# A change to a kernel

A Trainium2 kernel in Tile. Each change is traced through the code before it is run; then its result is given, and at the end why.

## The inputs

The reference program's inputs, by name, type and shape:

~~~text
x: float32 [3327, 1024]
adj: float32 [3327, 3327]
L0_gnn_adj_scaling_factor: float32 []
L0_gnn_weight: float32 [1024, 1024]
L0_gnn_wgt_alpha: float32 []
L0_gnn_act_alpha: float32 []
L0_gnn_act_alpha2: float32 []
L1_gnn_W: float32 [8, 1024, 64]
L1_gnn_a1: float32 [8, 64]
L1_gnn_a2: float32 [8, 64]
L1_gnn_W1: float32 [256, 512]
L1_gnn_b1: float32 [256]
L1_gnn_W2: float32 [256, 256]
L1_gnn_b2: float32 [256]
L1_gnn_W3: float32 [512, 256]
L1_gnn_b3: float32 [512]
L1_gnn_W4: float32 [1024, 512]
L1_gnn_b4: float32 [1024]
~~~

## The kernel

This version passes the check below.

~~~python
from contextlib import ExitStack
import concourse.bass as bass
import concourse.tile as tile
from concourse import mybir
from concourse._compat import with_exitstack
from concourse.masks import make_identity
F32 = mybir.dt.float32
BF16 = mybir.dt.bfloat16
F32R = mybir.dt.float32r
U8 = mybir.dt.uint8
I8 = mybir.dt.int8
AF = mybir.ActivationFunctionType
ALU = mybir.AluOpType
AX = mybir.AxisListType
PSUM = bass.MemoryType.PSUM
DRAM = bass.MemoryType.DRAM
P = 128
N = 3327
T = (N + P - 1) // P
NP = T * P
TH = T // 2
F = 1024
KF = F // P
FC = F // 512
NH = 8
HD = 64
EMB = NH * HD
HC = HD + 1
HW = 4 * HC
NPAIR = NH // 2
D1, D2, D3 = 256, 256, 512
EPS = 1e-5
SLOPE = 0.2
ROUND = 12582912.0
QA = 15.0
QW = 7.0
SUBS = [range(0, 7), range(7, 13), range(13, 20), range(20, 26)]
PARTS = SUBS
GT = 2
def rows_of(t):
    return min(P, N - t * P)
def row_pieces(t):
    n = rows_of(t)
    m = n - n % 16
    return [r for r in (slice(0, m), slice(m, n)) if r.stop > r.start]
@with_exitstack
def two_layer_kernel(
    ctx: ExitStack,
    tc: tile.TileContext,
    x: bass.AP,
    adj: bass.AP,
    adj_t: bass.AP,
    asf: bass.AP,
    w0: bass.AP,
    wgt_alpha: bass.AP,
    act_alpha: bass.AP,
    act_alpha2: bass.AP,
    w_heads: bass.AP,
    a1: bass.AP,
    a2: bass.AP,
    w1t: bass.AP,
    b1: bass.AP,
    w2t: bass.AP,
    b2: bass.AP,
    w3t: bass.AP,
    b3: bass.AP,
    w4t: bass.AP,
    b4: bass.AP,
    out: bass.AP,
):
    nc = tc.nc
    const = ctx.enter_context(tc.tile_pool(name="const", bufs=1))
    dram = ctx.enter_context(tc.tile_pool(name="dram", bufs=1, space=DRAM))
    small = ctx.enter_context(tc.tile_pool(name="small", bufs=4))
    ident = const.tile([P, P], F32, name="ident")
    make_identity(nc, ident)
    ident_b = const.tile([P, P], BF16, name="ident_b")
    nc.vector.tensor_copy(ident_b, ident)
    ones = const.tile([P, P], F32, name="ones")
    nc.gpsimd.memset(ones, 1.0)
    x1_d = dram.tile([NP, F], F32, name="x1_d")
    mask_d = dram.tile([T, P, T, P], U8, name="mask_d")
    feat_d = dram.tile([T, NH, P, HW], F32, name="feat_d")
    dsum_d = dram.tile([T, NPAIR, P, HW], F32, name="dsum_d")
    src_d = [dram.tile([NH, len(sub) * P], F32, name=f"src_d{i}") for i, sub in enumerate(SUBS)]
    enc_d = dram.tile([NP, EMB], F32, name="enc_d")
    const.tile([P, 120], F32, name="gap")
    ndst = const.tile([P, T, NH], F32, name="ndst")
    ratio = const.tile([P, T, NH], F32, name="ratio")
    def reciprocal(t, name):
        r = const.tile([P, 1], F32, name=name)
        nc.vector.reciprocal(r, t)
        return r
    def scaled(t, c, name):
        r = const.tile([P, 1], F32, name=name)
        nc.vector.tensor_scalar(r, t, c, None, ALU.mult)
        return r
    def load_rows(dst, ap, t):
        if rows_of(t) < P:
            nc.vector.memset(dst, 0.0)
        for r in row_pieces(t):
            nc.sync.dma_start(dst[r], ap[t * P + r.start : t * P + r.stop, :])
    def inverse_std(var, n, eps, tag):
        v, s, r, q = (small.tile([P, n], F32, tag=tag + c, name=tag + c) for c in "vsrq")
        nc.vector.tensor_scalar(v, var, eps, None, ALU.add)
        nc.scalar.activation(s, v, AF.Sqrt)
        nc.vector.reciprocal(r, s)
        nc.vector.tensor_tensor(q, v, r, ALU.mult)
        nc.vector.tensor_tensor(q, q, s, ALU.add)
        nc.vector.tensor_scalar(q, q, 0.5, None, ALU.mult)
        nc.vector.reciprocal(r, q)
        return r
    def statistics(stats, src, ordered=False):
        for c in range(FC):
            ins = nc.vector.bn_stats(stats[:, c, :], src[:, c * 512 : (c + 1) * 512])
            if ordered:
                tc.keep_in_program_order(ins)
    def normalised(dst, src):
        stats = small.tile([P, FC, 6], F32, tag="stats", name="stats")
        statistics(stats, src)
        mv = small.tile([P, 2], F32, tag="mv", name="mv")
        nc.vector.bn_aggr(mv, stats.rearrange("p c s -> p (c s)"))
        r = inverse_std(mv[:, 1:2], 1, EPS, "ln")
        nc.vector.tensor_scalar(dst, src, mv[:, 0:1], r, ALU.subtract, ALU.mult)
    def normaliser(mv, n, eps, factor, tag):
        rs = inverse_std(mv[:, :, 1], n, eps, tag)
        nc.vector.tensor_scalar(rs, rs, factor, None, ALU.mult)
        nb = small.tile([P, n], F32, tag=f"{tag}n", name=f"{tag}n")
        nc.vector.scalar_tensor_tensor(nb, mv[:, :, 0], -1.0, rs, ALU.mult, ALU.mult)
        return rs, nb
    def large(stack, name, shape, dtype=F32):
        pool = tc.tile_pool(name=name, bufs=1, side="right", reuse_waits="tile")
        return stack.enter_context(pool).tile(shape, dtype, name=name)
    with tc.tile_pool(name="wh", bufs=1, reuse_waits="tile") as whp, tc.tile_pool(
        name="at", bufs=2, reuse_waits="tile"
    ) as atp, tc.tile_pool(name="mm", bufs=2, space=PSUM) as mm_ps:
        def adjacency(t, js, mk):
            nj = len(js)
            r = slice(js[0], js[0] + nj)
            at = atp.tile([P, 7, P], F32, tag="at", name="at", bufs=3)[:, :nj]
            nc.sync.dma_start(at, adj_t[t][:, r, :])
            hi = atp.tile([P, 7, P], F32R, tag="hi", name="hi")[:, :nj]
            ins = nc.scalar.copy(hi, at)
            if t == 0:
                tc.keep_in_program_order(ins)
            lo = atp.tile([P, 7, P], F32R, tag="lo", name="lo")[:, :nj]
            nc.vector.tensor_tensor(lo, at, hi.bitcast(F32), ALU.subtract)
            nc.vector.tensor_scalar(mk[:, r], at, 0.0, None, ALU.is_gt)
            if js is PARTS[-1]:
                if t == T - 1:
                    nc.vector.memset(mk[:, :, rows_of(t) :], 1)
                nc.gpsimd.dma_start(mask_d[t], mk)
            return hi, lo
        def adjacencies():
            for t in range(T):
                mk = atp.tile([P, T, P], U8, tag="mk", name="mk")
                for js in PARTS:
                    yield adjacency(t, js, mk)
        columns = adjacencies()
        row = const.tile([1, 4], F32, name="row")
        for i, ap in enumerate((asf, wgt_alpha, act_alpha, act_alpha2)):
            nc.gpsimd.dma_start(row[:, i : i + 1], ap.rearrange("(o d) -> o d", o=1))
        every = const.tile([P, 4], F32, name="every")
        row_ps = mm_ps.tile([P, F], F32, tag="mm", name="row_ps")
        nc.tensor.matmul(row_ps[:, :4], ones[:1], row, start=True, stop=True)
        nc.vector.tensor_copy(every, row_ps[:, :4])
        asf_t, wa_t, aa_t, aa2_t = (every[:, i : i + 1] for i in range(4))
        r_asf = reciprocal(asf_t, "r_asf")
        r_wa = reciprocal(wa_t, "r_wa")
        r_aa = reciprocal(aa_t, "r_aa")
        r_aa2 = reciprocal(aa2_t, "r_aa2")
        act_delta = scaled(aa_t, 1.0 / QA, "act_delta")
        wgt_delta = scaled(wa_t, 1.0 / QW, "wgt_delta")
        sup_delta = scaled(aa2_t, 1.0 / QA, "sup_delta")
        to_q = scaled(r_aa, QA, "to_q")
        to_w = scaled(r_wa, QW, "to_w")
        to_s = const.tile([P, 1], F32, name="to_s")
        nc.vector.tensor_tensor(to_s, act_delta, wgt_delta, ALU.mult)
        nc.vector.tensor_scalar(to_s, to_s, r_aa2, QA, ALU.mult, ALU.mult)
        w_life = ExitStack()
        w = large(w_life, "w", [P, KF, F])
        with tc.tile_pool(name="s1", bufs=2, reuse_waits="tile") as s1, tc.tile_pool(
            name="s1_tp", bufs=2, space=PSUM, reuse_waits="tile"
        ) as tp_ps:
            w_int = s1.tile([P, KF, F], BF16, name="w_int", bufs=1)
            w_stats = s1.tile([P, KF, FC, 6], F32, name="w_stats", bufs=1)
            def average(col, tag):
                ps = mm_ps.tile([P, F], F32, tag="mm", name=f"{tag}p")
                nc.tensor.matmul(ps[:, 0:1], ones, col, start=True, stop=True)
                r = small.tile([P, 1], F32, name=tag)
                nc.vector.tensor_scalar(r, ps[:, 0:1], 1.0 / P, None, ALU.mult)
                return r
            ready = {}
            def fetch(t0):
                xs = s1.tile([P, GT, F], F32, name="xs")
                mv = s1.tile([P, GT, 2], F32, name="mv")
                for q, t in enumerate(range(t0, t0 + GT)):
                    load_rows(xs[:, q], x, t)
                return xs, mv
            def measure(group, q, ordered=False):
                xs, mv = group
                stats = s1.tile([P, FC, 6], F32, name="stats1")
                statistics(stats, xs[:, q], ordered)
                nc.vector.bn_aggr(mv[:, q], stats.rearrange("p c s -> p (c s)"))
            def normalise(group, t0):
                xs, mv = group
                rs, nb = normaliser(mv, GT, EPS, to_q, "l0")
                for q in range(GT):
                    ready[t0 + q] = xs[:, q], rs[:, q : q + 1], nb[:, q : q + 1]
            def load(t0):
                group = fetch(t0)
                for q in range(GT):
                    measure(group, q)
                normalise(group, t0)
            def quantise(t):
                xs, rs, nb = ready.pop(t)
                xb = s1.tile([P, F], U8, name="xb")
                nc.scalar.activation(xb, xs, AF.Relu, bias=nb, scale=rs)
                xq = s1.tile([P, F], BF16, name="xq")
                nc.vector.tensor_scalar(xq, xb, QA, None, ALU.min)
                return xq
            def transposed(xq):
                tp = tp_ps.tile([P, KF, P], BF16, name="tp")
                for k in range(KF):
                    nc.tensor.transpose(tp[:, k, :], xq[:, k * P : (k + 1) * P], ident_b)
                xqt = s1.tile([P, KF, P], BF16, name="xqt")
                nc.scalar.copy(xqt, tp)
                return xqt
            load(0)
            for k in range(KF):
                nc.sync.dma_start(w[:, k, :], w0[k * P : (k + 1) * P, :])
            xqs = {t: quantise(t) for t in range(GT)}
            xqts = {t: transposed(xqs.pop(t)) for t in range(GT)}
            for k in range(KF):
                statistics(w_stats[:, k], w[:, k, :])
            w_mv = small.tile([P, 2], F32, name="w_mv")
            nc.vector.bn_aggr(w_mv, w_stats.rearrange("p k c s -> p (k c s)"))
            mean = average(w_mv[:, 0:1], "w_mean")
            dev = small.tile([P, 1], F32, name="w_dev")
            nc.vector.tensor_scalar(dev, w_mv[:, 0:1], mean, None, ALU.subtract)
            nc.vector.scalar_tensor_tensor(dev, dev, dev, w_mv[:, 1:2], ALU.mult, ALU.add)
            var = average(dev, "w_var")
            whole = small.tile([P, 1, 2], F32, name="whole")
            nc.vector.tensor_copy(whole[:, :, 0], mean)
            nc.vector.tensor_scalar(whole[:, :, 1], var, F * F / (F * F - 1.0), None, ALU.mult)
            w_rs, w_nb = normaliser(whole, 1, 0.0, to_w, "w")
            group = fetch(GT)
            for c in range(FC):
                r = slice(c * 512, (c + 1) * 512)
                for k in range(KF):
                    if c == 1 and k % 4 == 2:
                        measure(group, k // 4, ordered=True)
                    wb = s1.tile([P, F], I8, tag="sb", name="wb")[:, :512]
                    if k % 4 == 3:
                        nc.vector.tensor_scalar(wb, w[:, k, r], mean, w_rs, ALU.subtract, ALU.mult)
                    else:
                        nc.scalar.activation(wb, w[:, k, r], AF.Identity, bias=w_nb, scale=w_rs)
                    nc.vector.tensor_scalar(w_int[:, k, r], wb, QW, -QW, ALU.min, ALU.max)
            normalise(group, GT)
            w_life.close()
            supp = ExitStack()
            s_int = [large(supp, f"s_int{t}", [P, F], F32R) for t in reversed(range(T))][::-1]
            whead = whp.tile([P, KF, EMB], F32, name="whead")
            a1_t = whp.tile([P, EMB], F32, name="a1_t")
            a2_t = whp.tile([P, EMB], F32, name="a2_t")
            def product(t, mm, c):
                for k in range(KF):
                    nc.tensor.matmul(
                        mm[:, c * 512 : (c + 1) * 512],
                        xqts[t][:, k, :],
                        w_int[:, k, c * 512 : (c + 1) * 512],
                        start=(k == 0),
                        stop=(k == KF - 1),
                    )
            mms = {t: mm_ps.tile([P, F], F32, tag="mm", name="mm") for t in range(GT)}
            for c in range(FC):
                for t in range(GT):
                    product(t, mms[t], c)
            for t in range(T):
                if t % GT == 0 and 0 < t < T - GT:
                    load(t + GT)
                if t == GT:
                    nc.sync.dma_start(whead, w_heads.rearrange("(k p) e -> p k e", p=P))
                    nc.sync.dma_start(a1_t, a1.partition_broadcast(P))
                    nc.sync.dma_start(a2_t, a2.partition_broadcast(P))
                if t == T - 2:
                    part = next(columns)
                if t + GT < T:
                    xqs[t + GT] = quantise(t + GT)
                if GT <= t + 1 < T:
                    xqts[t + 1] = transposed(xqs.pop(t + 1))
                if t < GT:
                    mm = mms[t]
                else:
                    mm = mm_ps.tile([P, F], F32, tag="mm", name="mm")
                    for c in range(FC):
                        product(t, mm, c)
                del xqts[t]
                sb = s1.tile([P, F], U8, tag="sb", name="sb")
                nc.scalar.activation(sb, mm, AF.Relu, scale=to_s)
                nc.vector.tensor_scalar(s_int[t], sb, QA, None, ALU.min)
        with tc.tile_pool(name="s2", bufs=2, reuse_waits="tile") as s2, tc.tile_pool(
            name="s2_tp", bufs=2, space=PSUM, reuse_waits="tile"
        ) as tp_ps, tc.tile_pool(name="s2_wh", bufs=2, space=PSUM, reuse_waits="tile") as wh_ps:
            def heads(t, h):
                ht = s2.tile([P, KF, P], F32, name="ht", bufs=1)
                for g in range(KF // 4):
                    tp = tp_ps.tile([P, 4, P], F32, tag="tp2", name="tp2")
                    for q in range(4):
                        k = 4 * g + q
                        nc.tensor.transpose(tp[:, q, :], h[:, k * P : (k + 1) * P], ident)
                    nc.scalar.activation(ht[:, 4 * g : 4 * g + 4, :], tp, AF.Relu)
                whm = wh_ps.tile([P, EMB], F32, name="whm")
                for k in range(KF):
                    nc.tensor.matmul(whm, ht[:, k, :], whead[:, k, :], start=(k == 0), stop=(k == KF - 1))
                wht = s2.tile([P, EMB], F32, name="wht", bufs=1)
                nc.scalar.copy(wht, whm)
                src = small.tile([P, NH], F32, name="src")
                dst = small.tile([P, NH], F32, name="dst")
                for a_t, e in ((a1_t, src), (a2_t, dst)):
                    prod = s2.tile([P, EMB], F32, name="prod", bufs=1)
                    nc.vector.tensor_tensor(prod, wht, a_t, ALU.mult)
                    nc.vector.tensor_reduce(
                        e, prod.rearrange("p (h d) -> p h d", d=HD), AX.X, ALU.add
                    )
                nc.vector.tensor_scalar(ndst[:, t], dst, -1.0, None, ALU.mult)
                nc.scalar.activation(ratio[:, t], src, AF.Exp, scale=1.0 - SLOPE)
                sp = tp_ps.tile([P, 4, P], F32, tag="tp2", name="sp")
                nc.tensor.transpose(sp[:NH, 0, :], src, ident)
                srct = s2.tile([NH, P], F32, name="srct")
                nc.scalar.copy(srct, sp[:NH, 0, :])
                for sub, d in zip(SUBS, src_d):
                    if t in sub:
                        nc.gpsimd.dma_start(d[:, (t - sub[0]) * P : (t - sub[0] + 1) * P], srct)
                ft = s2.tile([P, NH, 2, HC], F32, name="ft", bufs=1)
                wh3 = wht.rearrange("p (h d) -> p h d", d=HD)
                for q, slope in enumerate((1.0, SLOPE)):
                    nc.scalar.activation(ft[:, :, q, HD], dst, AF.Exp, scale=slope)
                    nc.vector.tensor_tensor(
                        ft[:, :, q, :HD], wh3, ft[:, :, q, HD:].to_broadcast([P, NH, HD]), ALU.mult
                    )
                fw = s2.tile([P, NH, 2, 2 * HC], F32R, name="fw", bufs=1)
                f2 = ft.rearrange("p h q c -> p h (q c)")
                nc.scalar.copy(fw[:, :, 0], f2)
                nc.vector.tensor_tensor(fw[:, :, 1], f2, fw[:, :, 0].bitcast(F32), ALU.subtract)
                dw = s2.tile([P, NPAIR, 2, 2, HC], F32R, name="dw", bufs=1)
                for q in range(2):
                    nc.scalar.copy(
                        dw[:, :, q],
                        fw[:, :, q, HC:].bitcast(F32).rearrange("p (g e) c -> p g e c", e=2),
                    )
                nc.gpsimd.dma_start(
                    feat_d[t].rearrange("h p c -> p h c"),
                    fw.bitcast(F32).rearrange("p h q c -> p h (q c)"),
                )
                nc.gpsimd.dma_start(
                    dsum_d[t].rearrange("g p c -> p g c"),
                    dw.bitcast(F32).rearrange("p g q e c -> p g (q e c)"),
                )
            before = None
            for t in range(T):
                xt = s2.tile([P, F], F32, name="xt2")
                load_rows(xt, x, t)
                mm = mm_ps.tile([P, F], F32, tag="mm", name="mm2")
                for js in PARTS:
                    hi, lo = part
                    part = next(columns, None)
                    for q, j in enumerate(js):
                        for which in (hi, lo):
                            for c in range(FC):
                                nc.tensor.matmul(
                                    mm[:, c * 512 : (c + 1) * 512],
                                    which[:, q, :],
                                    s_int[j][:, c * 512 : (c + 1) * 512],
                                    start=(j == 0 and which is hi),
                                    stop=(j == T - 1 and which is lo),
                                )
                y = s2.tile([P, F], F32, name="y")
                nc.scalar.activation(y, mm, AF.Copy, scale=r_asf)
                nc.vector.tensor_scalar(y, y, asf_t, sup_delta, ALU.mult, ALU.mult)
                nc.vector.tensor_tensor(xt, xt, y, ALU.add)
                nc.gpsimd.dma_start(x1_d[t * P : (t + 1) * P, :], xt)
                normalised(y, xt)
                if before is not None:
                    heads(*before)
                before = (t, y)
            heads(*before)
    supp.close()
    halves = [(SUBS[0], SUBS[1]), (SUBS[2], SUBS[3])]
    units = [(c, g) for c in range(2) for g in range(NPAIR)]
    attends = [(c, g, e, si) for c, g in units for e in range(2) for si in range(2)]
    STEPS = 4 * T
    EDGE = 13 * T
    START = T - 2
    FRONT = 4
    LATE = 2 * T + START
    wide = ctx.enter_context(ExitStack())
    xs = large(wide, "xs", [P, 7, 2, 2 * HC])
    masks = [None, large(wide, "mask1", [P, 6, T, P], U8)]
    early = ExitStack()
    dw = large(early, "dw", [P, T, HW], F32R)
    f_even = large(early, "f_even", [P, T, HW], F32R)
    masks[0] = large(early, "mask0", [P, 7, T, P], U8)
    with tc.tile_pool(name="f1", bufs=1, reuse_waits="tile") as f1p, tc.tile_pool(
        name="sel", bufs=4, reuse_waits="tile"
    ) as selp, tc.tile_pool(name="srow", bufs=2, reuse_waits="tile") as srowp, tc.tile_pool(name="mf", bufs=2, reuse_waits="tile") as mfp, tc.tile_pool(
        name="md", bufs=2, reuse_waits="tile"
    ) as mdp, tc.tile_pool(name="s3", bufs=1, reuse_waits="tile") as s3, tc.tile_pool(
        name="s3_acc", bufs=7, space=PSUM, reuse_waits="tile"
    ) as acc_ps, tc.tile_pool(name="s3_m", bufs=1, space=PSUM, reuse_waits="tile") as m_ps:
        f_odd = f1p.tile([P, T, HW], F32R, name="f_odd")
        def load_features(dst, ap, h, pieces):
            for js in pieces:
                r = slice(js[0], js[-1] + 1)
                nc.sync.dma_start(dst[:, r].bitcast(F32), ap[r, h].rearrange("t p c -> p t c"))
        def load_mask(si, sub):
            for b, t in enumerate(sub):
                nc.sync.dma_start(masks[si][:, b], mask_d[t])
        def load_src(i):
            c, g, e, si = attends[i]
            nb = len(halves[c][si])
            srow = srowp.tile([P, 7, P], F32, name="srow")
            nc.sync.dma_start(
                srow[:, :nb].rearrange("p b i -> p (b i)"),
                src_d[2 * c + si][2 * g + e].partition_broadcast(P),
            )
            return srow
        def all_edges():
            for u, (c, g) in enumerate(units):
                blocks = [t for sub in halves[c] for t in sub]
                resident = u == 0 or units[u - 1][0] == c
                md = mdp.tile([P, 13, 2 * HC], F32, tag="md", name="md")
                mds.append(md)
                def mask_of(i):
                    if resident:
                        return masks[0][:, i] if i < 7 else masks[1][:, i - 7]
                    mask = s3.tile([P, T, P], U8, tag="mask1", name="mask1", bufs=2)
                    nc.sync.dma_start(mask, mask_d[blocks[i]])
                    return mask
                upcoming = mask_of(0)
                for i in range(len(blocks)):
                    mask = upcoming
                    if i + 1 < len(blocks):
                        upcoming = mask_of(i + 1)
                    ps = m_ps.tile([P, 512], F32, tag="mps", name="mps")[:, :HW]
                    for j in range(T):
                        if j % TH == 0:
                            mf = mfp.tile([P, TH, P], F32R, tag="mf", name="mf")
                            nc.scalar.copy(mf, mask[:, j : j + TH, :])
                        nc.tensor.matmul(ps, mf[:, j % TH, :], dw[:, j, :], start=(j == 0), stop=(j == T - 1))
                        if j == T - 1:
                            if i in (0, 7):
                                part = mdp.tile([P, 7, 2, 2 * HC], F32, tag="part", name="part", bufs=1)
                            nc.scalar.copy(part[:, i % 7], ps.rearrange("p (q c) -> p q c", q=2))
                            if i in (6, 12):
                                r = slice(i - i % 7, i + 1)
                                n = i % 7 + 1
                                nc.vector.tensor_tensor(md[:, r], part[:, :n, 0], part[:, :n, 1], ALU.add)
                        yield
        def edge_steps(n):
            if n < START:
                return min(n, START)
            if n < LATE:
                return START + (EDGE - START) * (n - START) // (LATE - START)
            u, m = divmod(n - LATE, STEPS)
            if u == len(units) - 1:
                return EDGE * len(units)
            first = min(T, max(0, (m - 6) * 2))
            return EDGE * (u + 1) + first + (EDGE - T) * max(0, m - 19) // (STEPS - 19)
        mds = []
        late = None
        edges = all_edges()
        done = 0
        def close(h, sub, su, md):
            nb = len(sub)
            up, dn = su[:, :nb, 0], su[:, :nb, 1]
            for b, t in enumerate(sub):
                nc.scalar.activation(up[:, b], up[:, b], AF.Copy, scale=ratio[:, t, h : h + 1])
            nc.vector.tensor_tensor(dn, md, dn, ALU.subtract)
            nc.vector.tensor_tensor(up, up, dn, ALU.add)
            rs = small.tile([P, 7, 1], F32, tag="rs", name="rs")
            nc.vector.reciprocal(rs[:, :nb], up[:, :, HD:])
            ht = s3.tile([P, 7, HD], F32, tag="ht3", name="ht3", bufs=2)
            for b in range(nb):
                nc.scalar.activation(ht[:, b], up[:, b, :HD], AF.Copy, scale=rs[:, b])
            ex = s3.tile([P, 7, HD], F32, tag="ex", name="ex")
            nc.scalar.activation(ex[:, :nb], ht[:, :nb], AF.Relu, scale=-1.0)
            nc.scalar.activation(ex[:, :nb], ex[:, :nb], AF.Exp, scale=-1.0)
            nc.vector.scalar_tensor_tensor(ht[:, :nb], ex[:, :nb], -1.0, ht[:, :nb], ALU.add, ALU.max)
            nc.gpsimd.dma_start(
                enc_d[sub[0] * P : (sub[-1] + 1) * P, h * HD : (h + 1) * HD].rearrange(
                    "(b p) d -> p b d", p=P
                ),
                ht[:, :nb],
            )
        old, young = PARTS[:3], [range(20, 24), range(24, 25), range(25, 26)]
        load_mask(0, SUBS[0])
        srow = load_src(0)
        load_features(f_even, feat_d, 0, old)
        load_features(dw, dsum_d, 0, old)
        load_mask(1, SUBS[1])
        for js in young:
            load_features(f_even, feat_d, 0, [js])
            load_features(dw, dsum_d, 0, [js])
        load_features(f_odd, feat_d, 1, old + young)
        for i, (c, g, e, si) in enumerate(attends):
            if i == len(attends) - 1:
                early.close()
                mlp = ctx.enter_context(ExitStack())
                def nodes(name):
                    n = large(mlp, name, [P, T * HW])
                    return (
                        n[:, : 4 * EMB].rearrange("p (q e) -> p q e", q=4),
                        n[:, 4 * EMB : 4 * (EMB + F)].rearrange("p (q e) -> p q e", q=4),
                    )
                weights = large(mlp, "weights", [P, T * HW])
                enc_x1 = [nodes("nodes0")]
                rest = large(mlp, "rest", [P, 7 * NP // 4])
                bb4 = rest[:, :F]
                bb1, bb2, bb3 = (rest[:, F + 4 * q : F + 4 * q + 4] for q in range(3))
                h1_0 = rest[:, F + 16 : F + 16 + D1 // P * 512].rearrange("p (m c) -> p m c", c=512)
                enct0 = rest[:, 2 * F + 16 : 2 * F + 16 + EMB // P * 512].rearrange(
                    "p (k c) -> p k c", c=512
                )
                w_at = iter((0, EMB * D1 // P, (EMB * D1 + D1 * D2) // P, (EMB * D1 + D1 * D2 + D2 * D3) // P))
                def weight(ap, k, m):
                    at = next(w_at)
                    wt = weights[:, at : at + k * m].rearrange("p (k m) -> p k m", k=k)
                    nc.sync.dma_start(wt, ap.rearrange("(k p) m -> p k m", p=P))
                    return wt
                def load_nodes(i, t0):
                    enc, x1 = enc_x1[i]
                    for q, t in enumerate(range(t0, min(t0 + 4, T))):
                        nc.sync.dma_start(enc[:, q, :], enc_d[t * P : (t + 1) * P, :])
                    for q, t in enumerate(range(t0, min(t0 + 4, T))):
                        nc.sync.dma_start(x1[:, q, :], x1_d[t * P : (t + 1) * P, :])
                load_nodes(0, 0)
                w1 = weight(w1t, EMB // P, D1)
                with nc.allow_non_contiguous_dma(reason="biases of a few hundred elements"):
                    for bb, ap in ((bb1, b1), (bb2, b2), (bb3, b3)):
                        m = ap.shape[0] // P
                        nc.sync.dma_start(bb[:, :m], ap.rearrange("(m p) -> p m", p=P))
                w2, w3 = weight(w2t, D1 // P, D2), weight(w3t, D2 // P, D3)
                w4 = weight(w4t, D3 // P, F)
                nc.sync.dma_start(bb4, b4.partition_broadcast(P))
                def first_layer():
                    for k in range(EMB // P):
                        tp = m_ps.tile([P, 512], F32, tag="mps", name="tp0")
                        for q in range(4):
                            nc.tensor.transpose(
                                tp[:, q * P : (q + 1) * P],
                                enc_x1[0][0][:, q, k * P : (k + 1) * P],
                                ident,
                            )
                        nc.scalar.copy(enct0[:, k], tp)
                        yield
                    for m in range(D1 // P):
                        ps = m_ps.tile([P, 512], F32, tag="mps", name="h0_ps")
                        for k in range(EMB // P):
                            nc.tensor.matmul(
                                ps,
                                w1[:, k, m * P : (m + 1) * P],
                                enct0[:, k],
                                start=(k == 0),
                                stop=(k == EMB // P - 1),
                            )
                            if k == EMB // P - 1:
                                nc.scalar.activation(
                                    h1_0[:, m], ps, AF.Relu, bias=bb1[:, m : m + 1]
                                )
                            yield
                first_group = first_layer()
            h = 2 * g + e
            sub, mask = halves[c][si], masks[si]
            nb = len(sub)
            f = f_odd if e else f_even
            srow_next = load_src(i + 1) if i + 1 < len(attends) else None
            accs = [acc_ps.tile([P, HW], F32, tag="acc", name="acc") for _ in sub]
            for j in range(T):
                n = i * T + j
                k, m = divmod(n - 20, 2 * T)
                if m == 0 and 1 <= k < 2 * len(units) - 1:
                    ck, gk = units[(k + 1) // 2]
                    load_features(f_even if k % 2 else f_odd, feat_d, 2 * gk + (k + 1) % 2, [range(T)])
                u, m = divmod(n - LATE, STEPS)
                if m == 0 and 0 <= u < len(units) - 1:
                    load_features(dw, dsum_d, units[u + 1][1], PARTS)
                if n in (STEPS * NPAIR - T, STEPS * NPAIR):
                    si1 = (n - (STEPS * NPAIR - T)) // T
                    load_mask(si1, halves[1][si1])
                sel = selp.tile([P, 7, P], F32R, tag="sel", name="sel")
                nc.vector.scalar_tensor_tensor(
                    sel[:, :nb],
                    srow[:, :nb],
                    ndst[:, j, h : h + 1],
                    mask[:, :, j, :],
                    ALU.is_gt,
                    ALU.mult,
                )
                for b in range(nb):
                    nc.tensor.matmul(
                        accs[b], sel[:, b, :], f[:, j, :], start=(j == 0), stop=(j == T - 1)
                    )
                while done < edge_steps(n + 1):
                    next(edges)
                    done += 1
                    if done % T == 0:
                        break
                if i == len(attends) - 1 and FRONT <= j and (j < FRONT + 4 or j % 2 == 0):
                    next(first_group, None)
                if j == START and late is not None:
                    late()
                    late = None
            srow = srow_next
            md = mds[i // 4][:, sub[0] - 13 * c : sub[0] - 13 * c + nb, e * HC : (e + 1) * HC]
            for b in range(nb):
                nc.scalar.copy(xs[:, b], accs[b].rearrange("p (q c) -> p q c", q=2))
            su = s3.tile([P, 7, 2, HC], F32, tag="su", name="su")
            s2d = su.rearrange("p b q c -> p b (q c)")
            nc.vector.tensor_tensor(s2d[:, :nb], xs[:, :nb, 0], xs[:, :nb, 1], ALU.add)
            late = lambda h=h, sub=sub, su=su, md=md: close(h, sub, su, md)
            if e == 1:
                late()
                late = None
    with tc.tile_pool(name="s4", bufs=2, reuse_waits="tile") as s4, tc.tile_pool(
        name="s4_ps", bufs=4, space=PSUM, reuse_waits="tile"
    ) as ps_p, tc.tile_pool(name="s4_o", bufs=2, space=PSUM, reuse_waits="tile") as o_ps:
        enc_x1.append(nodes("nodes1"))
        def dense(xt, k_n, wt, bt, m_n, cols, tag):
            yt = s4.tile([P, m_n, 512], F32, tag=tag, name=tag)
            for m in range(m_n):
                ps = ps_p.tile([P, 512], F32, tag="ps", name=f"{tag}_ps")
                for k in range(k_n):
                    nc.tensor.matmul(
                        ps[:, :cols],
                        wt[:, k, m * P : (m + 1) * P],
                        xt[:, k, :cols],
                        start=(k == 0),
                        stop=(k == k_n - 1),
                    )
                nc.scalar.activation(
                    yt[:, m, :cols], ps[:, :cols], AF.Relu, bias=bt[:, m : m + 1]
                )
            return yt
        for g, t0 in enumerate(range(0, T, 4)):
            tiles = range(t0, min(t0 + 4, T))
            cols = len(tiles) * P
            enc, x1 = enc_x1[g % 2]
            if t0 + 4 < T:
                load_nodes((g + 1) % 2, t0 + 4)
            if g == 0:
                h1 = h1_0
            else:
                enct = s4.tile([P, EMB // P, 512], F32, name="enct")
                for k in range(EMB // P):
                    tp = ps_p.tile([P, 512], F32, tag="ps", name="tp4")
                    for q, t in enumerate(tiles):
                        nc.tensor.transpose(
                            tp[:, q * P : (q + 1) * P], enc[:, q, k * P : (k + 1) * P], ident
                        )
                    nc.scalar.copy(enct[:, k, :cols], tp[:, :cols])
                h1 = dense(enct, EMB // P, w1, bb1, D1 // P, cols, "h1")
            h2 = dense(h1, D1 // P, w2, bb2, D2 // P, cols, "h2")
            h3 = dense(h2, D2 // P, w3, bb3, D3 // P, cols, "h3")
            for q, t in enumerate(tiles):
                nc.vector.tensor_tensor(x1[:, q, :], x1[:, q, :], bb4, ALU.add)
                ps = o_ps.tile([P, F], F32, name="o")
                for c in range(FC):
                    for k in range(D3 // P):
                        nc.tensor.matmul(
                            ps[:, c * 512 : (c + 1) * 512],
                            h3[:, k, q * P : (q + 1) * P],
                            w4[:, k, c * 512 : (c + 1) * 512],
                            start=(k == 0),
                            stop=(k == D3 // P - 1),
                        )
                yo = s4.tile([P, F], F32, name="yo")
                for c in [slice(0, 512), slice(512, F)] if t == T - 1 else [slice(0, F)]:
                    nc.vector.tensor_tensor(yo[:, c], ps[:, c], x1[:, q, c], ALU.add)
                    for r in row_pieces(t):
                        nc.sync.dma_start(out[t * P + r.start : t * P + r.stop, c], yo[r, c])
def kernel(**inputs):
    import numpy as np
    import concourse.bacc as bacc
    from concourse.bass_utils import run_bass_kernel_spmd
    a = {name: np.asarray(v) for name, v in inputs.items()}
    adj_t = np.pad(a["adj"].T, ((0, NP - N), (0, NP - N)))
    given = {
        "x": a["x"],
        "adj": np.pad(a["adj"], ((0, 0), (0, NP - N))),
        "adj_t": adj_t.reshape(T, P, T, P).transpose(2, 1, 0, 3),
        "asf": a["L0_gnn_adj_scaling_factor"].reshape(1),
        "w0": a["L0_gnn_weight"],
        "wgt_alpha": a["L0_gnn_wgt_alpha"].reshape(1),
        "act_alpha": a["L0_gnn_act_alpha"].reshape(1),
        "act_alpha2": a["L0_gnn_act_alpha2"].reshape(1),
        "w_heads": a["L1_gnn_W"].transpose(1, 0, 2).reshape(F, EMB),
        "a1": a["L1_gnn_a1"].reshape(EMB),
        "a2": a["L1_gnn_a2"].reshape(EMB),
        "w1t": a["L1_gnn_W1"].T,
        "b1": a["L1_gnn_b1"],
        "w2t": a["L1_gnn_W2"].T,
        "b2": a["L1_gnn_b2"],
        "w3t": a["L1_gnn_W3"].T,
        "b3": a["L1_gnn_b3"],
        "w4t": a["L1_gnn_W4"].T,
        "b4": a["L1_gnn_b4"],
    }
    nc = bacc.Bacc("TRN2", target_bir_lowering=False, num_devices=1)
    arrays, args = {}, []
    for name, v in given.items():
        v = np.ascontiguousarray(v)
        arrays[f"in_{name}"] = v
        args.append(
            nc.dram_tensor(f"in_{name}", v.shape, mybir.dt.from_np(v.dtype), kind="ExternalInput").ap()
        )
    args.append(nc.dram_tensor("out_0", (N, F), F32, kind="ExternalOutput").ap())
    with tile.TileContext(nc) as tc:
        two_layer_kernel(tc, *args)
    return run_bass_kernel_spmd(nc, [arrays], core_ids=[0]).results[0]["out_0"]
~~~

## The check

Each version is built for the chip and then run in the instruction-level simulator with its race detector on. The run must end, and the outputs must be finite and agree with the reference within bounds. A version can fail by a data race, a semaphore race, a deadlock, NaN or inf, wrong values, a read of memory that it has not written, or a refusal by the build. The simulator fills memory that was never written with NaN and refuses most reads of bytes that still belong to an earlier tile. Tile gives a tile its slot at its first write; tiles of one tag take their slots in the order in which the code first writes them, while other ready work may be reordered; a deadlock over slots is found when the kernel is built. The race detector takes semaphore waits and drains, with what follows from them, as order. Queue order serves between TensorE's matmuls and transposes, except in the row-tile case below; on another engine it does not order a compute instruction's write after an earlier compute instruction's read, whatever the distance. It also counts as data races, when nothing orders them, two engines on one PSUM bank and 32-partition quadrant, reads included; two matmuls from different row tiles of one tiling mode into one bank and quadrant; and two Pool instructions in which different Q7 cores both read or both write the same 16 partitions, the cores being counted from each operand's start partition. A wait on an engine's compute instruction covers its earlier compute instructions. Most reads of SBUF or PSUM bytes last written under another tensor's name are refused, padding included.

## Change 1, to the kernel above

~~~diff
--- before.py
+++ after.py
@@ -393,7 +393,8 @@
     EDGE = 13 * T
     START = T - 2
     FRONT = 4
-    LATE = 2 * T + START
+    LATE = 62
+    LAST = 14
     wide = ctx.enter_context(ExitStack())
     xs = large(wide, "xs", [P, 7, 2, 2 * HC])
     masks = [None, large(wide, "mask1", [P, 6, T, P], U8)]
@@ -462,37 +463,64 @@
                 return min(n, START)
             if n < LATE:
                 return START + (EDGE - START) * (n - START) // (LATE - START)
-            u, m = divmod(n - LATE, STEPS)
-            if u == len(units) - 1:
-                return EDGE * len(units)
+            u = min((n - LATE) // STEPS, len(units) - 2)
+            m = n - LATE - STEPS * u
+            span = STEPS + (LAST if u == len(units) - 2 else 0)
             first = min(T, max(0, (m - 6) * 2))
-            return EDGE * (u + 1) + first + (EDGE - T) * max(0, m - 19) // (STEPS - 19)
+            rest = (EDGE - T) * max(0, m - 19) // (span - 19)
+            return EDGE * (u + 1) + first + min(rest, EDGE - T)
         mds = []
-        late = None
         edges = all_edges()
         done = 0
-        def close(h, sub, su, md):
+        def close(i):
+            c, g, e, si = attends[i]
+            h = 2 * g + e
+            sub = halves[c][si]
             nb = len(sub)
+            md = mds[i // 4][:, sub[0] - 13 * c : sub[0] - 13 * c + nb, e * HC : (e + 1) * HC]
+            sums = EDGE * (i // 4) + (EDGE if si else 7 * T)
+            yield 0
+            su = s3.tile([P, 7, 2, HC], F32, tag="su", name="su")
+            s2d = su.rearrange("p b q c -> p b (q c)")
+            pin(nc.vector.tensor_tensor(s2d[:, :nb], xs[:, :nb, 0], xs[:, :nb, 1], ALU.add))
             up, dn = su[:, :nb, 0], su[:, :nb, 1]
             for b, t in enumerate(sub):
                 nc.scalar.activation(up[:, b], up[:, b], AF.Copy, scale=ratio[:, t, h : h + 1])
-            nc.vector.tensor_tensor(dn, md, dn, ALU.subtract)
-            nc.vector.tensor_tensor(up, up, dn, ALU.add)
+            yield sums
+            pin(nc.vector.tensor_tensor(dn, md, dn, ALU.subtract))
+            yield 0
+            pin(nc.vector.tensor_tensor(up, up, dn, ALU.add))
+            yield 0
             rs = small.tile([P, 7, 1], F32, tag="rs", name="rs")
-            nc.vector.reciprocal(rs[:, :nb], up[:, :, HD:])
+            pin(nc.vector.reciprocal(rs[:, :nb], up[:, :, HD:]))
             ht = s3.tile([P, 7, HD], F32, tag="ht3", name="ht3", bufs=2)
             for b in range(nb):
                 nc.scalar.activation(ht[:, b], up[:, b, :HD], AF.Copy, scale=rs[:, b])
             ex = s3.tile([P, 7, HD], F32, tag="ex", name="ex")
             nc.scalar.activation(ex[:, :nb], ht[:, :nb], AF.Relu, scale=-1.0)
             nc.scalar.activation(ex[:, :nb], ex[:, :nb], AF.Exp, scale=-1.0)
-            nc.vector.scalar_tensor_tensor(ht[:, :nb], ex[:, :nb], -1.0, ht[:, :nb], ALU.add, ALU.max)
+            yield 0
+            pin(
+                nc.vector.scalar_tensor_tensor(
+                    ht[:, :nb], ex[:, :nb], -1.0, ht[:, :nb], ALU.add, ALU.max
+                )
+            )
             nc.gpsimd.dma_start(
                 enc_d[sub[0] * P : (sub[-1] + 1) * P, h * HD : (h + 1) * HD].rearrange(
                     "(b p) d -> p b d", p=P
                 ),
                 ht[:, :nb],
             )
+        def pin(ins):
+            tc.keep_in_program_order(ins)
+        closing = []
+        def close_more():
+            if closing and closing[0][1] <= done:
+                gen = closing[0][0]
+                need = next(gen, None)
+                closing[0] = gen, need
+                if need is None:
+                    closing.pop(0)
         old, young = PARTS[:3], [range(20, 24), range(24, 25), range(25, 26)]
         load_mask(0, SUBS[0])
         srow = load_src(0)
@@ -608,20 +636,15 @@
                         break
                 if i == len(attends) - 1 and FRONT <= j and (j < FRONT + 4 or j % 2 == 0):
                     next(first_group, None)
-                if j == START and late is not None:
-                    late()
-                    late = None
+                if j % (2 if len(closing) > 1 else 3) == 2:
+                    close_more()
             srow = srow_next
-            md = mds[i // 4][:, sub[0] - 13 * c : sub[0] - 13 * c + nb, e * HC : (e + 1) * HC]
             for b in range(nb):
                 nc.scalar.copy(xs[:, b], accs[b].rearrange("p (q c) -> p q c", q=2))
-            su = s3.tile([P, 7, 2, HC], F32, tag="su", name="su")
-            s2d = su.rearrange("p b q c -> p b (q c)")
-            nc.vector.tensor_tensor(s2d[:, :nb], xs[:, :nb, 0], xs[:, :nb, 1], ALU.add)
-            late = lambda h=h, sub=sub, su=su, md=md: close(h, sub, su, md)
-            if e == 1:
-                late()
-                late = None
+            gen = close(i)
+            closing.append((gen, next(gen)))
+        while closing:
+            close_more()
     with tc.tile_pool(name="s4", bufs=2, reuse_waits="tile") as s4, tc.tile_pool(
         name="s4_ps", bufs=4, space=PSUM, reuse_waits="tile"
     ) as ps_p, tc.tile_pool(name="s4_o", bufs=2, space=PSUM, reuse_waits="tile") as o_ps:
~~~

### Trace

1. The hunks, in order.
 - `LATE` becomes 62 and `LAST = 14` is new. With T = 26, `STEPS` = 104, `EDGE` = 338 and `START` = 24, the old `LATE` was 76.
 - `edge_steps` gets a longer span for the last unit and a cap on the rest. It touches only the count of emitted edge steps.
 - `close` becomes a generator that takes `i`. It now makes `su`, reads `xs`, reads `mds[i // 4]` and writes `enc_d`, with `yield` values as thresholds on `done`.
 - `pin` keeps the vector instructions of a close in program order. `closing` and `close_more` are new and hold only Python state.
 - In the attend loop, `late()` at `j == START` becomes `close_more()` at `j % (2 if len(closing) > 1 else 3) == 2`.
 - After each attend, the immediate `su` sum and the `e == 1` close go. A generator is queued instead, and `while closing` drains the queue at the end.

2. `edge_steps`. For n from 24 and below 62 it returns 24 + 314·(n−24)//38, which gives 189 at n = 44 and 329 at n = 61. At n = 62, u = 0 and m = 0, so the value is 338 and the join is monotone. At the last call n = 832, u = min(7, 6) = 6, m = 146 and span = 118. The rest, 312·127//99, is capped to 312, and 338·7 + 26 + 312 = 2704 = 8·338. The cap is reached at m = 118, n = 804, so the `break` at each multiple of T leaves ample trips. All edge steps are emitted, so the last threshold, 338·7 + 338 = 2704, is met and the `while closing` loop ends in Python.

3. Calls needed per close. `next(gen)` at the append reaches the first `yield 0`. Call 1 emits `su` and returns `sums`. Call 2 emits `dn`, call 3 `up`, and call 4 `rs`, `ht` and `ex`. Call 5 emits the last vector operation and the DMA to `enc_d`, and then the generator is popped. That makes five calls, with call 2 gated by `done`.

4. The first close by hand: generator 0 during attend 1, n = 26 to 51. `len(closing)` is 1, so calls come at j = 2, 5, 8, 11, 14, 17, 20 and 23. Call 1 happens at j = 2. `sums` is 7·26 = 182. At j = 14, n + 1 = 41 and `done` is 164, so j = 5 to 14 do nothing. At j = 16 the target is 24 + 314·19//38 = 181. At j = 17 the target is 189, but the loop breaks at 182 because 182 % 26 = 0; 182 <= 182 holds and call 2 is made. Call 3 is at j = 20 and call 4 at j = 23. No further j satisfies the test, so call 5 is still owed. Attend 1 ends by appending generator 1, and `len(closing)` is 2.

5. What happens with two entries? The test becomes `j % 2 == 2`. A remainder by 2 is 0 or 1, so the test is false for every j. `close_more` is not called in attend 2, which ends with three entries, and nothing brings the length down. The state holds through attend 31, whose end leaves 32 generators queued. Generator 0 has call 5 left and the others have emitted nothing. All their instructions come after the loop.

6. Consequence for `xs`. `xs` is one tile, and `nc.scalar.copy(xs[:, b], accs[b]...)` rewrites it after every attend. `su` of generators 1 to 31 is now traced after the copies of attend 31, so each reads the last attend's sums. As dataflow, every one of those `su` depends on attend 31. Taken alone this would give wrong values.

7. Consequence for `enc_d`. `load_nodes(0, 0)` is traced at the start of attend 31 and reads rows of `enc_d`. The first write to `enc_d` is in call 5 of generator 0, now after the loop. The read would precede every write of that buffer.

8. Consequence for `md`: does the late reader collide with slot reuse? `md = mdp.tile([P, 13, 2 * HC], ..., tag="md")` has two slots. Unit 2's first write is `nc.vector.tensor_tensor(md[:, r], part...)` at its block i = 6. By then units 0 and 1 hold both slots. The slot of unit 0 is released after its last reader, the `dn` subtraction of generator 3, and generators 1 to 3 emit that only after the loop. So unit 2's write waits for generator 3, whose `su` needs `xs` of attend 31.

9. Can attend 31 run ahead of that write? Unit 2's block 7 takes a new `part` (bufs=1), which waits for the blocked `tensor_tensor` to read the old one. Block 7's `nc.scalar.copy(part[:, i % 7], ps...)` stops, then `mps` (one slot) stays held, and the edge matmuls with their `mf` copies stop behind it. Units 2 and 3 have c = 0 and are `resident`, so their later `mf` copies read `masks[1]`. `load_mask(1, halves[1][1])` is emitted at n = 416, after unit 3's edges (finished near n = 374), and must wait for those reads before overwriting. Attend 31 has c = 1 and si = 1, so its `sel` reads the reloaded `masks[1]`.

10. The chain closes: md of unit 2 → release of md of unit 0 → `dn` of generator 3 → `su` → `xs` of attend 31 → `sel` → reload of `masks[1]` → `mf` copies of units 2 and 3 → `mps` → `part` → md of unit 2. Reordering ready work cannot break it, since each link is data or a slot. The pinned vector order adds the same constraint: `dn` of generator 3 is kept behind the md write that it must release.

11. Remaining places. `su` is [P, 7, 2, HC] in a single slot as before, `ht3` keeps two, and no tile grew. The close's operands are the same SBUF views on VectorE and ScalarE. The Trainium skill says GpSimd cannot access PSUM, and the only GpSimd instruction here is the DMA from `ht` in SBUF, so that is legal.

12. Weighing. Stale `xs` and the early read of `enc_d` are real, but both need a program that gets past slot allocation. The md cycle is certain on every schedule and should be met while the kernel is built. The forecast is a deadlock, with a refused or NaN read of `enc_d` the next likely.

Verdict before the run: it deadlocks (chance of passing: 2 in 100).

### Result

The version deadlocked.

~~~text
DeadlockException: Deadlock detected!
Tile mask1_12578 (needed by I-12579, InstDMACopy from kernel.py::439) is waiting for a slot of tag 'mask1' (without tag= or offset=, a tile's tag is its name) of pool 's3' (bufs=2); all of that tag's slots are held by mask1_12405, mask1_12407.
Tile md_9662 (needed by I-10388, InstTensorTensor from kernel.py::459) is waiting for a slot of tag 'md' (without tag= or offset=, a tile's tag is its name) of pool 'md' (bufs=2); all of that tag's slots are held by md_7226, md_8291.
Tile part_10498 (needed by I-10499, InstTensorCopy from kernel.py::455) is waiting for a slot of tag 'part' (without tag= or offset=, a tile's tag is its name) of pool 'md' (bufs=1); all of that tag's slots are held by part_9815.
Tile mps_10508 (needed by I-10511, InstMatmult from kernel.py::451) is waiting for a slot of tag 'mps' (without tag= or offset=, a tile's tag is its name) of pool 's3_m' (bufs=1); all of that tag's slots are held by mps_10399.
Tile mf_10597 (needed by I-10598, InstTensorCopy from kernel.py::450) is waiting for a slot of tag 'mf' (without tag= or offset=, a tile's tag is its name) of pool 'mf' (bufs=2); all of that tag's slots are held by mf_10509, mf_10548.
Tile srow_13252 (needed by I-13253, InstDMACopy from kernel.py::424) is waiting for a slot of tag 'srow' (without tag= or offset=, a tile's tag is its name) of pool 'srow' (bufs=2); all of that tag's slots are held by srow_12523, srow_12873.
If the tiles on a line above must be live at the same time, raise bufs= for their tag or give some of them another tag.
  line 741, in kernel: with tile.TileContext(nc) as tc:
~~~

## Trying a fix

Steps 5 and 8 found it: `j % 2 == 2` never holds, so `md_9662`, needed by I-10388, waits on `md_7226` and `md_8291`; the other lines follow. The repair must make the test reachable for both divisors; `(j + 1) % ... == 0` keeps every third j.

~~~diff
--- before.py
+++ after.py
@@ -637,5 +637,5 @@
                 if i == len(attends) - 1 and FRONT <= j and (j < FRONT + 4 or j % 2 == 0):
                     next(first_group, None)
-                if j % (2 if len(closing) > 1 else 3) == 2:
+                if (j + 1) % (2 if len(closing) > 1 else 3) == 0:
                     close_more()
             srow = srow_next
~~~

Generator 0 gets call 5 at j = 1 of attend 2; generator 1 starts at j = 2 and ends at j = 20. Generator 29 passes its gate at n = 803 and ends at j = 5 of attend 31, where generator 30 starts at j = 8. Each `su` is thus traced before `xs` is rewritten, `md` is freed before its reuse, and rows 0 to 511 of `enc_d` precede `load_nodes`. No tile grows. Pinned order is the remaining risk. Chance of passing: 90 in 100.

The patched version passed the check.

The run confirms that reachable calls in both periods let the build finish and the outputs pass; the patched version was not run on a chip. The patch cures the fault: each close again emits its `su` before `xs` is rewritten. It adds no order beyond the change's own pins and gives up no part of the change. The printed code shows no second place to mend.

## Why change 1 failed

A tile waits at its first write while all slots of its tag are held, and a slot is freed only after the last access to its tile, read or write, wherever the code emits that access. The message shows the waits for held slots, and the check above says that a tile gets its slot at its first write. Before the change, the `su` sum followed each attend at once, and the rest of a close ran at `j == START`, which every attend reaches, or at once for `e == 1`.

On a chip. The build stops while the instructions are being ordered, so no program exists and nothing reaches a chip.

The trace in hindsight. The forecast of a deadlock was right. Step 5 decided it, after step 4 counted generator 0 one call short; steps 8 to 10 foretold the message's `md`, `part`, `mps` and `mf` waits, and these steps hold. Step 10's remark that pinning keeps `dn` "behind the md write" rests on a guess: what `keep_in_program_order` does is not printed, and the cycle stands without it. The trace does not cover the `mask1` and `srow` waits, likely backlog behind the same cycle. The stale `xs` and the early `enc_d` read of steps 6 and 7 were never reached, since the build stopped first. The patched version lacks both: each `su` is emitted before the next copies into `xs`, and the rows that `load_nodes(0, 0)` reads are written by closes emitted well before attend 31.

To carry over. Where a change drains a queue of deferred work on a modulo test whose period varies, check that the compared remainder is below every period. Then count whether the last readers of each slot are emitted before that tag's next tile needs the slot.
